# A change to a kernel

A Trainium2 kernel in raw Bass for eight cores. Each change is traced through the code before it is run; then its result is given, and at the end why.

## The inputs

From the reference program:

~~~python
kernel_name = 'mk_seq_preln_d1_jaxref_2048_7141a3'
~~~

The reference program's inputs, by name, type and shape, before any split over the cores:

~~~text
L0_attn_x: float32 [1, 16384, 2048]
L0_attn_W: float32 [2048, 2048]
L0_attn_lam_logit: float32 [4]
L0_attn_eta: float32 [4]
L0_attn_gamma: float32 [2048]
L0_attn_beta: float32 [2048]
L0_ffn_SU_ug: float32 [2048]
L0_ffn_SU_dp: float32 [8192]
L0_ffn_Wscale_ug: float32 [16384]
L0_ffn_Wscale_dp: float32 [2048]
L0_ffn_W_up: float32 [8192, 2048]
L0_ffn_W_gate: float32 [8192, 2048]
L0_ffn_W_down: float32 [2048, 8192]
~~~

## The kernel

This version passes the check below. Parts that the changes do not touch are left out, as marked.

~~~python
import numpy as np
import contextlib
import concourse.bass as bass
import concourse.mybir as mybir
from concourse.bass_utils import run_bass_kernel_spmd
F32 = mybir.dt.float32
BF16 = mybir.dt.bfloat16
AF = mybir.ActivationFunctionType
ALU = mybir.AluOpType
AX = mybir.AxisListType
NCORE = 8
T = 2048
D = 2048
J = 8192
TC = T // 128
# ... lines 16 to 21 stand in the diff
    nc = bass.Bass("TRN2", target_bir_lowering=False)
# ... lines 23 to 31 stand in the diff
    betain = nc.dram_tensor("betain", [1, D], F32, kind="ExternalInput")
    suugin = nc.dram_tensor("suugin", [1, D], F32, kind="ExternalInput")
    sudpin = nc.dram_tensor("sudpin", [64, 128], F32, kind="ExternalInput")
    wsupin = nc.dram_tensor("wsupin", [64, 128], F32, kind="ExternalInput")
    wsgin = nc.dram_tensor("wsgin", [64, 128], F32, kind="ExternalInput")
    wsdpin = nc.dram_tensor("wsdpin", [1, D], F32, kind="ExternalInput")
# ... lines 38 to 40 left out
    tmsin = nc.dram_tensor("tmsin", [128, 128], F32, kind="ExternalInput")
    mgein = nc.dram_tensor("mgein", [128, 128], F32, kind="ExternalInput")
    riotain = nc.dram_tensor("riotain", [128, 4], F32, kind="ExternalInput")
    grid4in = nc.dram_tensor("grid4in", [4, 128], F32, kind="ExternalInput")
    expoin = nc.dram_tensor("expoin", [128, PREV], F32, kind="ExternalInput")
# ... lines 46 to 55 stand in the diff
    def sb(stack, name, shape, dt=F32):
        return stack.enter_context(nc.sbuf_tensor(name, shape, dt))
    def ps(stack, name, shape, dt=F32):
        return stack.enter_context(nc.psum_tensor(name, shape, dt))
    s_const = sem("s_const")
# ... lines 61 to 78 stand in the diff
    pe_xt = sem("pe_xt")
    pe_bc = sem("pe_bc")
    pe_mrow = sem("pe_mrow")
    pe_z = sem("pe_z")
    pe_h = sem("pe_h")
# ... lines 84 to 91 stand in the diff
    dv_lam = sem("dv_lam")
    dv_scal = sem("dv_scal")
    dv_row = sem("dv_row")
# ... lines 95 to 100 left out
    dv_bc = sem("dv_bc")
# ... lines 102 to 104 left out
    dv_carry = sem("dv_carry")
    dv_x2 = sem("dv_x2")
# ... lines 107 to 113 stand in the diff
    ac_step = sem("ac_step")
    ac_sq = sem("ac_sq")
    ac_rs = sem("ac_rs")
    ac_w4 = sem("ac_w4")
    ac_xt = sem("ac_xt")
    ac_z = sem("ac_z")
# ... lines 120 to 126 stand in the diff
    tms_s = sb(top, "tms_s", [128, 128], F32)
    mge_s = sb(top, "mge_s", [128, 128], F32)
    riota_s = sb(top, "riota_s", [128, 4], F32)
    grid4_s = sb(top, "grid4_s", [4, 128], F32)
    consts = sb(top, "consts", [128, 8], F32)
# ... lines 132 to 137 left out
    bmf = sb(top, "bmf", [128, 128], F32)
    cscr = sb(top, "cscr", [128, 128], F32)
    clcoef = sb(top, "clcoef", [128, 4], BF16)
    aloc = sb(top, "aloc", [4, 128], BF16)
    amc = [sb(top, f"amc{i}", [4, 128], BF16) for i in range(2)]
# ... lines 143 to 204 stand in the diff
        pe.wait_ge(ac_lam, 3)
        pe.matmul(pstat[:, 0:4], onesr[0:1, :], srow[0:1, 4:8], start=True, stop=True)
        pe.matmul(pstat[:, 4:8], onesr[0:1, :], srow[0:1, 8:12], start=True, stop=True)
        for i in range(4):
            ins = pe.transpose(pstat[0:4, 8 + i:9 + i], srow[0:1, 4 * i:4 * i + 4],
                               i128f_s[0:1, 0:1])
        ins.then_inc(pe_scal, 1)
        pe.wait_ge(dv_scal, 3)
        for i in range(3):
            pe.wait_ge(s_row, 16 * (i + 1))
            if i:
                pe.wait_ge(dv_row, i)
            pe.transpose(pstat[:, 64 * i:64 * i + 64], rowload[0:64, :],
                         i128f_s[0:64, 0:64]).then_inc(pe_row, 1)
        for k in range(PREV):
            b = k % 2
            pe.wait_ge(dv_cast, k + 1)
            for c in range(DC):
                x0 = (3 + b) * D + c * 128
                ins = pe.matmul(pp2[:, 4 * c:4 * c + 4], wzT_s[:, x0:x0 + 128], w4b[b][:, :],
                                start=(k == 0 and c == 0), stop=(k == PREV - 1 and c == DC - 1))
            ins.then_inc(pe_pp, 1)
# ... lines 227 to 236 left out
        pe.wait_ge(s_rowb, 32)
        pe.wait_ge(dv_row, 3)
        for i, row in enumerate((gam_b, bet_b)):
            for s in range(4):
                if 4 * i + s:
                    pe.wait_ge(dv_bc, 4 * i + s)
                pe.matmul(pstat[:, 0:512], onesb[0:1, :], row[0:1, s * 512:(s + 1) * 512],
                          start=True, stop=True).then_inc(pe_bc, 1)
        pe.wait_ge(dv_bc, 8)
        pe.wait_ge(dv_pev, 1)
        pe.wait_ge(s_wz, 16 * DC)
        for s in range(4):
            if s:
                pe.wait_ge(dv_m, s)
            for c in range(DC):
                ins = pe.matmul(pstat[0:4, 0:512], pprev_bf[:, 4 * c:4 * c + 4],
                                wzT_s[:, c * D + s * 512:c * D + (s + 1) * 512],
                                start=(c == 0), stop=(c == DC - 1))
            ins.then_inc(pe_mrow, 1)
        pe.wait_ge(dv_m, 4)
        for j in range(TC):
            b = j % 2
            for hh in range(2):
                n = 2 * j + hh
                pe.wait_ge(ac_xt, (j + 1) * DC)
# ... lines 262 to 265 left out
                for c in range(DC):
                    for s in range(2):
                        e0 = c * D + hh * 1024 + s * 512
                        ins = pe.matmul(pz2[hh][:, s * 512:(s + 1) * 512],
# ... lines 270 to 272 left out
                ins.then_inc(pe_z, 1)
# ... lines 274 to 277 left out
                if n == 0:
                    pe.wait_ge(ac_xt, TC * DC)
                for s in range(2):
# ... lines 281 to 284 left out
                    ins = pe.matmul(ph2[hh][:, q], amc[b][:, :], marow[0:4, e],
                                    start=False, stop=True)
                ins.then_inc(pe_h, 1)
                for s in range(2):
                    e = slice(hh * 1024 + s * 512, hh * 1024 + (s + 1) * 512)
                    ins = pe.matmul(pz2[hh][0:4, s * 512:(s + 1) * 512], clcoef[:, :], zbf[:, e],
                                    start=True, stop=True)
                ins.then_inc(pe_cl, 1)
        pe.wait_ge(s_row, 64)
        pe.wait_ge(dv_hev, 2 * TC)
        pe.wait_ge(dv_carry, 2 * TC)
        for s in range(4):
            if s:
                pe.wait_ge(dv_bc, 8 + s)
            pe.matmul(pH[0][:, 0:512], onesr[0:1, :], su_b[0:1, s * 512:(s + 1) * 512],
                      start=True, stop=True).then_inc(pe_bc, 1)
        pe.wait_ge(dv_bc, 12)
        for j in range(TC):
            pe.wait_ge(dv_u, j + 1)
            for c in range(DC):
# ... lines 305 to 307 left out
                pe.transpose(ptB[c % 2][:, 0:128], HhB[j % 2][:, c * 128:(c + 1) * 128],
                             i128b_s[:, :]).then_inc(pe_ut, 1)
        pe.wait_ge(ac_ut, TC * DC)
        for n in range(4 * DC):
            if n >= 2:
                pe.wait_ge(ac_uh, n - 1)
# ... lines 314 to 370 stand in the diff
        def step(ins):
            steps[0] += 1
            ins.then_inc(dv_step, 1)
        def wait_step():
            dv.wait_ge(dv_step, steps[0])
# ... lines 376 to 391 left out
        dv.memset(onesb[:, :], 1.0).then_inc(dv_set, 1)
        dv.memset(carry[:, :], 0.0).then_inc(dv_set, 1)
        dv.memset(carry_bf[:, :], 0.0).then_inc(dv_set, 1)
# ... lines 395 to 399 left out
        dv.tensor_scalar_mul(srow[0:1, 12:16], srow[0:1, 4:8], 128.0).then_inc(dv_lam, 1)
        dv.wait_ge(pe_scal, 1)
# ... lines 402 to 411 stand in the diff
            wait_step()
            dv.tensor_scalar(cscr[:, :], tms_s[:, :], lnlam_b[:, k:k + 1], None,
                             ALU.mult).then_inc(dv_ex, 1)
            dv.wait_ge(ac_ex, k + 1)
            step(dv.tensor_scalar(cscr[:, :], cscr[:, :], eta_b[:, k:k + 1], None, ALU.mult))
# ... lines 417 to 429 left out
        dv.tensor_scalar(a4t[:, :], a4t[:, :], scol[0:4, 1:2], None, ALU.mult).then_inc(dv_ex, 1)
# ... lines 431 to 433 left out
        for k in range(PREV):
# ... lines 435 to 443 left out
            dv.tensor_scalar(w4f[:, :], lnlam_b[:, :], expo_s[:, k:k + 1], None,
                             ALU.mult).then_inc(dv_w4, 1)
# ... lines 446 to 467 left out
            if j >= 2:
                dv.wait_ge(pe_xt, (j - 1) * DC)
            else:
                dv.wait_ge(pe_pp, k)
            dv.tensor_scalar(Hh[g][:, :], G[g][:, :], statc[:, 1:2], statc[:, 4:5],
                             ALU.add, ALU.mult).then_inc(dv_xn, 1)
        dv.wait_ge(pe_pp, PREV)
        dv.tensor_copy(pprev_bf[:, :], pp2[:, 0:64]).then_inc(dv_pev, 1)
        for i, row in enumerate((gam_b, bet_b)):
            for s in range(4):
                dv.wait_ge(pe_bc, 4 * i + s + 1)
# ... lines 479 to 497 left out
        for j in range(TC):
            b, sp = j % 2, 8 * (j % 2)
            for hh in range(2):
# ... lines 501 to 503 left out
                if j >= 2:
                    dv.wait_ge(dv_x2, j - 1)
                dv.tensor_copy(hb2[b][:, half], ph2[hh][:, :]).then_inc(dv_hev, 1)
# ... lines 507 to 510 left out
                dv.tensor_copy(carry_bf[0:4, half], carry[0:4, half]).then_inc(dv_carry, 1)
# ... lines 512 to 526 left out
            dv.tensor_add(G[b][:, :], hb2[b][:, :], G[b][:, :]).then_inc(dv_x2, 1)
        su_scale = 1.0 / (SCALE * float(np.sqrt(D)))
        for s in range(4):
            dv.wait_ge(pe_bc, 8 + s + 1)
            dv.tensor_scalar_mul(su_b[:, s * 512:(s + 1) * 512], pH[0][:, 0:512],
                                 su_scale).then_inc(dv_bc, 1)
        dv.wait_ge(dv_bc, 12)
        for j in range(TC):
# ... lines 535 to 540 left out
            if j >= 2:
                dv.wait_ge(pe_ut, (j - 1) * DC)
# ... lines 543 to 549 left out
            for dist in (1, 2, 4, 8):
                q, g = dist * 128, DC // (2 * dist)
                vv = HhB[b][:, :].rearrange("p (g two q) -> p g two q", two=2, q=q)
# ... lines 553 to 555 left out
                step(dv.tensor_sub(vv[:, :, 1, :], vv[:, :, 0, :], vv[:, :, 1, :]))
                wait_step()
                if dist < 8:
                    step(dv.tensor_copy(vv[:, :, 0, :], t))
                    wait_step()
# ... lines 561 to 630 stand in the diff
        def rstd(sp):
            stats[0] += 1
# ... lines 633 to 637 left out
            ac.activation(statc[:, sp + 4:sp + 5], statc[:, sp + 4:sp + 5], AF.Exp,
                          scale=consts[:, 2:3]).then_inc(ac_rs, 1)
        ac.wait_ge(s_const, 16 * 11)
        ac.wait_ge(dv_set, 8)
        ac.activation(srow[0:1, 0:4], srow[0:1, 0:4], AF.Exp,
                      scale=consts[0:1, 3:4]).then_inc(ac_lam, 1)
# ... lines 644 to 654 left out
        for k in range(PREV):
# ... lines 656 to 679 left out
            for c in range(DC):
                ac.wait_ge(pe_xt, j * DC + c + 1)
# ... lines 682 to 686 left out
        for j in range(TC):
            b, sp = j % 2, 8 * (j % 2)
            for hh in range(2):
# ... lines 690 to 693 left out
                ac.copy(zbf[:, hh * 1024:(hh + 1) * 1024], pz2[hh][:, :]).then_inc(ac_z, 1)
# ... lines 695 to 699 left out
            if j >= 2:
                ac.wait_ge(dv_x2, j - 1)
# ... lines 702 to 704 left out
        for j in range(TC):
            b, sp = j % 2, 8 * (j % 2)
            ac.wait_ge(s_g[b], 16 * (16 + j // 2 + 1))
            ac.wait_ge(ac_sq, stats[0])
            if j < 2:
# ... lines 710 to 716 stand in the diff
                ac.wait_ge(pe_ut, j * DC + c + 1)
                ac.copy(uT_s[:, c * T + j * 128:c * T + (j + 1) * 128],
                        ptB[c % 2][:, 0:128]).then_inc(ac_ut, 1)
        for n in range(4 * DC):
# ... lines 721 to 738 stand in the diff
                         (grid4_s, grid4in), (expo_s, expoin), (pmask_s, pmaskin)):
            sy.dma_start(out=dst[:, :], in_=src[:, :]).then_inc(s_const, 16)
        sy.dma_start(out=srow[0:1, 0:4], in_=lamlog[:, :]).then_inc(s_const, 16)
        sy.dma_start(out=srow[0:1, 8:12], in_=etain[:, :]).then_inc(s_const, 16)
        sy.dma_start(out=rowload[:, :], in_=sudpin[:, :]).then_inc(s_row, 16)
        sy.wait_ge(dv_row, 1)
        sy.dma_start(out=rowload[:, :], in_=wsupin[:, :]).then_inc(s_row, 16)
        sy.wait_ge(pe_row, 2)
        sy.dma_start(out=rowload[:, :], in_=wsgin[:, :]).then_inc(s_row, 16)
        for j in range(TC):
            if j >= 2:
                sy.wait_ge(ac_xt, (j - 1) * DC)
            sy.dma_start(out=G[j % 2][:, :],
                         in_=xown[j * 128:(j + 1) * 128, :]).then_inc(s_g[j % 2], 16)
        for j in range(TC):
# ... lines 754 to 758 left out
            sy.dma_start(out=G[b][:, :], in_=xown[j * 128:(j + 1) * 128, :]).then_inc(s_g[b], 16)
            sy.wait_ge(dv_x2, j + 1)
            sy.dma_start(out=x2_dram[j * 128:(j + 1) * 128, :],
                         in_=G[b][:, :]).then_inc(s_x2st[b], 16)
        sy.wait_ge(pe_h, 2 * TC)
        sy.dma_start(out=su_b[0:1, :], in_=suugin[:, :]).then_inc(s_row, 16)
        for j in range(TC):
            b = j % 2
            sy.wait_ge(s_x2st[b], 16 * 8)
            if j >= 2:
# ... lines 769 to 835 stand in the diff
        for k in range(PREV):
            if k >= 3:
                gp.wait_ge(ac_w4, k - 2)
                gp.wait_ge(dv_cast, k - 2)
# ... lines 840 to 842 left out
            if k % 10 == 9 and c <= 15:
                gp.dma_start(out=wzT_s[:, c * D:(c + 1) * D],
                             in_=wzT[c * 128:(c + 1) * 128, :]).then_inc(s_wz, 16)
        gp.wait_ge(pe_pp, PREV)
        gp.wait_ge(ac_w4, PREV)
        gp.wait_ge(dv_cast, PREV)
# ... lines 849 to 878 stand in the diff
    blk.scalar(act_program)
    blk.sync(sp_program)
    blk.gpsimd(pool_program)
    top.close()
# ... lines 883 to 889 left out
def kernel(**inputs):
# ... lines 891 to 900 left out
    ws_dp = np.asarray(inputs["L0_ffn_Wscale_dp"]).reshape(1, D)
    W_up = np.asarray(inputs["L0_ffn_W_up"])
    W_gate = np.asarray(inputs["L0_ffn_W_gate"])
    W_down = np.asarray(inputs["L0_ffn_W_down"])
# ... lines 905 to 913 stand in the diff
    ti = np.arange(128, dtype=np.float32)
    tms = (ti[None, :] - ti[:, None]).astype(np.float32)
    mge = (ti[None, :] >= ti[:, None]).astype(np.float32)
# ... lines 917 to 923 stand in the diff
        "wsupin": np.ascontiguousarray(ws_ug[:J].reshape(64, 128)).astype(np.float32),
        "wsgin": np.ascontiguousarray(ws_ug[J:].reshape(64, 128)).astype(np.float32),
        "wsdpin": ws_dp.astype(np.float32),
# ... lines 927 to 931 left out
    for c in range(NCORE):
        tau = np.arange(128, dtype=np.float64)[:, None]
        jj = np.arange(PREV, dtype=np.float64)[None, :]
# ... lines 935 to 949 left out
~~~

## The check

Each version is built for the chip and then run in the instruction-level simulator with its race detector on. The run must end, and the outputs must be finite and agree with the reference within bounds. A version can fail by a data race, a semaphore race, a deadlock, NaN or inf, wrong values, a read of memory that it has not written, or a refusal by the build. The simulator fills memory that was never written with NaN and refuses most reads of bytes that still belong to an earlier tile.

## Change 1, to the kernel above

~~~diff
--- before.py
+++ after.py
@@ -16,6 +16,8 @@
 DC = D // 128
 JC = J // 128
 PREV = (NCORE - 1) * TC
+NB = D // 64
+NS = 4 * JC
 EPS = 1e-5
 SCALE = 64.0
 def build_nc():
@@ -23,9 +25,8 @@
     xfull = nc.dram_tensor("xfull", [PREV * 128, D], F32, kind="ExternalInput")
     xown = nc.dram_tensor("xown", [T, D], F32, kind="ExternalInput")
     wzT = nc.dram_tensor("wzT", [D, D], F32, kind="ExternalInput")
-    wupT = nc.dram_tensor("wupT", [D, J], F32, kind="ExternalInput")
-    wgateT = nc.dram_tensor("wgateT", [D, J], F32, kind="ExternalInput")
-    wdnT = nc.dram_tensor("wdnT", [J, D], F32, kind="ExternalInput")
+    wug = nc.dram_tensor("wug", [2 * JC, 128, DC * 128], F32, kind="ExternalInput")
+    wdn = nc.dram_tensor("wdn", [NB, 128, JC * 64], F32, kind="ExternalInput")
     lamlog = nc.dram_tensor("lamlog", [1, 4], F32, kind="ExternalInput")
     etain = nc.dram_tensor("etain", [1, 4], F32, kind="ExternalInput")
     gammain = nc.dram_tensor("gammain", [1, D], F32, kind="ExternalInput")
@@ -46,10 +47,8 @@
     pmaskin = nc.dram_tensor("pmaskin", [128, PREV], F32, kind="ExternalInput")
     yout = nc.dram_tensor("yout", [T, D], F32, kind="ExternalOutput")
     x2_dram = nc.dram_tensor("x2_dram", [T, D], F32, kind="Internal")
-    wup_bf = nc.dram_tensor("wup_bf", [D, J], BF16, kind="Internal")
-    wgate_bf = nc.dram_tensor("wgate_bf", [D, J], BF16, kind="Internal")
-    v_dram = nc.dram_tensor("v_dram", [J, T], BF16, kind="Internal")
-    v2_dram = nc.dram_tensor("v2_dram", [J, T], BF16, kind="Internal")
+    v_dram = nc.dram_tensor("v_dram", [4, 128, JC, 512], BF16, kind="Internal")
+    wdh_dram = nc.dram_tensor("wdh_dram", [NB, 128, JC, 64], BF16, kind="Internal")
     top = contextlib.ExitStack()
     def sem(name):
         return top.enter_context(nc.semaphore(name))
@@ -61,18 +60,18 @@
     s_row = sem("s_row")
     s_g = [sem("s_g0"), sem("s_g1")]
     s_x2st = [sem("s_x2st0"), sem("s_x2st1")]
-    s_slab = [sem("s_slab0"), sem("s_slab1")]
+    s_wst = [sem(f"s_wst{i}") for i in range(3)]
+    s_wdn = sem("s_wdn")
+    s_wdh = sem("s_wdh")
     s_vst = [sem("s_vst0"), sem("s_vst1")]
-    s_vq = [sem("s_vq0"), sem("s_vq1")]
-    s_v2st = [sem("s_v2st0"), sem("s_v2st1")]
-    s_v2sl = [sem("s_v2sl0"), sem("s_v2sl1")]
-    s_ep = [sem("s_ep0"), sem("s_ep1")]
-    s_y = [sem("s_y0"), sem("s_y1")]
+    s_vp = [sem(f"s_vp{i}") for i in range(8)]
+    s_wr = [sem(f"s_wr{i}") for i in range(8)]
+    s_wsd = sem("s_wsd")
+    s_x2 = [sem(f"s_x2{i}") for i in range(8)]
+    s_y = [sem(f"s_y{i}") for i in range(8)]
     s_rowb = sem("s_rowb")
     s_px = [sem("s_px0"), sem("s_px1"), sem("s_px2")]
     s_wz = sem("s_wz")
-    s_wbf = sem("s_wbf")
-    s_dn = [sem("s_dn0"), sem("s_dn1")]
     pe_scal = sem("pe_scal")
     pe_row = sem("pe_row")
     pe_pp = sem("pe_pp")
@@ -84,8 +83,10 @@
     pe_cl = sem("pe_cl")
     pe_ut = sem("pe_ut")
     pe_uh = sem("pe_uh")
-    pe_ug = sem("pe_ug")
-    pe_vh = sem("pe_vh")
+    pe_gate = sem("pe_gate")
+    pe_up = sem("pe_up")
+    pe_wh = sem("pe_wh")
+    pe_q = sem("pe_q")
     pe_dn = sem("pe_dn")
     dv_step = sem("dv_step")
     dv_set = sem("dv_set")
@@ -107,7 +108,10 @@
     dv_u = sem("dv_u")
     dv_v = sem("dv_v")
     dv_bf = sem("dv_bf")
-    dv_acc = sem("dv_acc")
+    dv_raw = sem("dv_raw")
+    dv_wh = sem("dv_wh")
+    dv_vsc = sem("dv_vsc")
+    dv_t = sem("dv_t")
     dv_y = sem("dv_y")
     ac_lam = sem("ac_lam")
     ac_ex = sem("ac_ex")
@@ -120,7 +124,8 @@
     ac_ut = sem("ac_ut")
     ac_uh = sem("ac_uh")
     ac_sil = sem("ac_sil")
-    ac_vh = sem("ac_vh")
+    ac_wc = sem("ac_wc")
+    ac_wh = sem("ac_wh")
     h128_s = sb(top, "h128_s", [128, 128], BF16)
     i128f_s = sb(top, "i128f_s", [128, 128], F32)
     i128b_s = sb(top, "i128b_s", [128, 128], BF16)
@@ -143,62 +148,73 @@
     a4t = sb(top, "a4t", [4, 128], F32)
     rowload = sb(top, "rowload", [64, 128], F32)
     sudpT = sb(top, "sudpT", [128, 64], F32)
+    vscT = sb(top, "vscT", [128, 64], F32)
     wsupT = sb(top, "wsupT", [128, 64], F32)
     wsgT = sb(top, "wsgT", [128, 64], F32)
-    marow = sb(top, "marow", [4, D], BF16)
-    carry = sb(top, "carry", [4, D], F32)
-    carry_bf = sb(top, "carry_bf", [4, D], BF16)
     pprev_bf = sb(top, "pprev_bf", [128, 64], BF16)
     expo_s = sb(top, "expo_s", [128, PREV], F32)
     pmask_s = sb(top, "pmask_s", [128, PREV], F32)
     statc = sb(top, "statc", [128, 16], F32)
     w4f = sb(top, "w4f", [128, 4], F32)
     w4b = [sb(top, f"w4b{i}", [128, 4], BF16) for i in range(2)]
-    G = [sb(top, f"G{i}", [128, D], F32) for i in range(2)]
     onesb = sb(top, "onesb", [1, 128], BF16)
     with contextlib.ExitStack() as st:
         ptA = [ps(st, f"ptA{i}", [128, 1024], BF16) for i in range(2)]
         pstat = ps(st, "pstat", [128, 512])
         pp2 = ps(st, "pp2", [128, 512])
+    K = 1024
+    arena = nc.sbuf_base
+    def at(name, shape, dt, off):
+        return nc.alloc_sbuf_tensor_at(name, shape, dt, offset=arena + off)
+    wzT_s = at("wzT_s", [128, DC * D], BF16, 0)
+    xlnT_s = at("xlnT_s", [128, DC * T], BF16, 64 * K)
+    gam_b = at("gam_b", [128, D], BF16, 128 * K)
+    bet_b = at("bet_b", [128, D], BF16, 132 * K)
+    zbf = at("zbf", [128, D], BF16, 136 * K)
+    hb2 = [at(f"hb{i}", [128, D], F32, (140 + 8 * i) * K) for i in range(2)]
+    Hh = [at(f"H{i}", [128, D], BF16, (156 + 4 * i) * K) for i in range(2)]
+    sqA = at("sqA", [128, 1024], BF16, 164 * K)
+    marow = at("marow", [4, D], BF16, 166 * K)
+    carry = at("carry", [4, D], F32, 170 * K)
+    carry_bf = at("carry_bf", [4, D], BF16, 178 * K)
+    G = [at(f"G{i}", [128, D], F32, (182 + 8 * i) * K) for i in range(2)]
+    uT_s = at("uT_s", [128, DC * T], BF16, 0)
+    HhB = [at(f"HB{i}", [128, D], BF16, (104 + 4 * i) * K) for i in range(2)]
+    G2h = at("G2h", [128, 1024], F32, 112 * K)
+    su_b = at("su_b", [128, D], F32, 116 * K)
+    btmp = at("btmp", [128, 1024], BF16, 124 * K)
+    sqB = at("sqB", [128, D], BF16, 128 * K)
+    win = at("win", [128, JC * 64], F32, 64 * K)
+    wbp = at("wbp", [128, JC * 64], BF16, 80 * K)
+    wbq = at("wbq", [128, JC * 64], BF16, 88 * K)
+    wbf = [at(f"wbf{i}", [128, JC * 64], BF16, (96 + 8 * i) * K) for i in range(2)]
+    who = at("who", [128, JC * 64], BF16, 112 * K)
+    wst = [at(f"wst{i}", [128, DC * 128], F32, (144 + 8 * i) * K) for i in range(3)]
+    wcb = [at(f"wcb{i}", [128, DC * 128], BF16, (168 + 4 * i) * K) for i in range(4)]
+    vch = [at(f"vch{i}", [128, T], BF16, (184 + 4 * i) * K) for i in range(2)]
+    silb = [at(f"silb{i}", [128, 512], F32, (192 + 2 * i) * K) for i in range(2)]
+    vb = [at(f"vb{i}", [128, JC * 512], BF16, (64 - 64 * i) * K) for i in range(2)]
+    wr = [at(f"wr{i}", [128, 8 * 4 * 64], BF16, (128 + 4 * i) * K) for i in range(8)]
+    xe = [at(f"xe{i}", [128, 512], F32, (160 + 2 * i) * K) for i in range(8)]
+    ye = [at(f"ye{i}", [128, 512], F32, (176 + 2 * i) * K) for i in range(4)]
+    wsd_b = at("wsd_b", [128, D], F32, 184 * K)
     with contextlib.ExitStack() as st:
-        wzT_s = sb(st, "wzT_s", [128, DC * D], BF16)
-        xlnT_s = sb(st, "xlnT_s", [128, DC * T], BF16)
-        gam_b = sb(st, "gam_b", [128, D], BF16)
-        bet_b = sb(st, "bet_b", [128, D], BF16)
-        zbf = sb(st, "zbf", [128, D], BF16)
-        hb2 = [sb(st, f"hb{i}", [128, D], F32) for i in range(2)]
-        Hh = [sb(st, f"H{i}", [128, D], BF16) for i in range(2)]
-        sqA = sb(st, "sqA", [128, 1024], BF16)
         ph2 = [ps(st, f"ph{i}", [128, 1024]) for i in range(2)]
         pz2 = [ps(st, f"pz{i}", [128, 1024]) for i in range(2)]
     with contextlib.ExitStack() as st:
-        uT_s = sb(st, "uT_s", [128, DC * T], BF16)
-        HhB = [sb(st, f"HB{i}", [128, D], BF16) for i in range(2)]
-        G2h = sb(st, "G2h", [128, 1024], F32)
-        su_b = sb(st, "su_b", [128, D], F32)
-        wslab = [sb(st, f"wslab{i}", [128, 16 * 256], BF16) for i in range(2)]
-        gslab = [sb(st, f"gslab{i}", [128, 16 * 256], BF16) for i in range(2)]
-        btmp = sb(st, "btmp", [128, 1024], BF16)
-        silb2 = sb(st, "silb2", [128, 1024], F32)
-        vtmp2 = sb(st, "vtmp2", [128, 1024], F32)
-        vchB = [sb(st, f"vchB{i}", [128, T], BF16) for i in range(2)]
-        with contextlib.ExitStack() as st2:
-            ptB = [ps(st2, f"ptB{i}", [128, 1024], BF16) for i in range(2)]
-            pH = [ps(st2, f"pH{i}", [128, 512]) for i in range(2)]
-        pu = [ps(st, f"pu{i}", [128, 1024]) for i in range(2)]
-        pg = [ps(st, f"pg{i}", [128, 1024]) for i in range(2)]
+        ptB = [ps(st, f"ptB{i}", [128, 1024], BF16) for i in range(2)]
+        pH = [ps(st, f"pH{i}", [128, 512]) for i in range(2)]
     with contextlib.ExitStack() as st:
-        vq = [sb(st, f"vq{i}", [128, JC * 256], BF16) for i in range(2)]
-        btmp2 = sb(st, "btmp2", [128, 32 * 256], BF16)
-        pq = [ps(st, f"pq{i}", [128, 512]) for i in range(2)]
-    with contextlib.ExitStack() as st:
-        accs = [sb(st, f"acc{i}", [128, TC * 512], F32) for i in range(2)]
-        v2sl = [sb(st, f"v2sl{i}", [128, 8 * T], BF16) for i in range(2)]
-        wdsl = [sb(st, f"wdsl{i}", [128, 8 * 512], BF16) for i in range(2)]
-        ep = [sb(st, f"ep{i}", [128, 512], F32) for i in range(2)]
-        wsdp_b = sb(st, "wsdp_b", [128, D], BF16)
-        pd = [ps(st, f"pd{i}", [128, 512]) for i in range(4)]
-    pep = pd[3]
+        bank = [ps(st, f"bank{i}", [128, 512]) for i in range(8)]
+    pu = [bank[0], bank[2], bank[4]]
+    pg = [bank[1], bank[3], bank[5]]
+    pw = [bank[6], bank[7]]
+    pd = [[bank[2], bank[3], bank[6], bank[7]], [bank[0], bank[1], bank[4], bank[5]]]
+    def wr_mov(i, k):
+        return wr[i][:, :].rearrange("p (b c d) -> p b c d", b=8, c=4)[:, :, k, :]
+    def wh_product(n, part):
+        b, k = (n - 7) // 5, (n - 7) % 5
+        return 8 * b + 2 * k + part if 0 <= b < NB and k < 4 else None
     def own_after(k):
         return k // 7 if k % 7 == 6 else None
     def pe_program(pe):
@@ -314,57 +330,57 @@
             u0 = (n // 4) * T + (n % 4) * 512
             pe.matmul(pH[n % 2][:, 0:512], h128_s[:, :], uT_s[:, u0:u0 + 512],
                       start=True, stop=True).then_inc(pe_uh, 1)
+        def wh_matmul(n, part):
+            m = wh_product(n, part)
+            if m is None:
+                return
+            b, i = m // 8, m % 8
+            pe.wait_ge(dv_wh, b + 1)
+            if m >= 2:
+                pe.wait_ge(ac_wh, m - 1)
+            pe.matmul(pw[part][:, :], h128_s[:, :], wbf[b % 2][:, i * 512:(i + 1) * 512],
+                      start=True, stop=True).then_inc(pe_wh, 1)
         pe.wait_ge(ac_uh, 4 * DC)
-        for jc in range(JC):
-            w, jj = jc // 2, jc % 2
-            pe.wait_ge(s_slab[w % 2], 16 * 32 * (w // 2 + 1))
-            for hh in range(2):
-                n = 2 * jc + hh
-                if n >= 2:
-                    pe.wait_ge(dv_v, n - 1)
-                for dst, slab in ((pu[hh], wslab[w % 2]), (pg[hh], gslab[w % 2])):
-                    for c in range(DC):
-                        w0 = c * 256 + jj * 128
-                        for s in range(2):
-                            u0 = c * T + hh * 1024 + s * 512
-                            ins = pe.matmul(dst[:, s * 512:(s + 1) * 512], slab[:, w0:w0 + 128],
-                                            uT_s[:, u0:u0 + 512],
-                                            start=(c == 0), stop=(c == DC - 1))
-                ins.then_inc(pe_ug, 1)
-        pe.wait_ge(dv_v, 2 * JC)
-        for e in range(8):
-            p = e % 2
-            pe.wait_ge(s_vq[p], 16 * 8 * (e // 2 + 1))
-            for c in range(JC):
-                n = e * JC + c
-                if n >= 2:
-                    pe.wait_ge(ac_vh, n - 1)
-                pe.matmul(pq[c % 2][:, 0:256], h128_s[:, :], vq[p][:, c * 256:(c + 1) * 256],
-                          start=True, stop=True).then_inc(pe_vh, 1)
-        pe.wait_ge(s_rowb, 48)
-        pe.wait_ge(ac_vh, 8 * JC)
-        for s in range(4):
-            if s:
-                pe.wait_ge(dv_bc, 12 + s)
-            pe.matmul(pd[0][:, :], onesb[0:1, :], wsdp_b[0:1, s * 512:(s + 1) * 512],
-                      start=True, stop=True).then_inc(pe_bc, 1)
-        pe.wait_ge(dv_bc, 16)
-        for g in range(32):
-            p = g % 2
-            pe.wait_ge(s_v2sl[p], 16 * 4 * (g // 2 + 1))
-            pe.wait_ge(s_dn[p], 16 * 12 * (g // 2 + 1))
-            for t in range(TC):
-                n = g * TC + t
-                if t >= 3:
-                    pe.wait_ge(dv_acc, n - 2)
-                elif g:
-                    pe.wait_ge(dv_acc, n - t - 1 - (TC - 1 - t) % 3 + 1)
-                for jj in range(8):
-                    ins = pe.matmul(pd[t % 3][:, :],
-                                    v2sl[p][:, jj * T + t * 128:jj * T + (t + 1) * 128],
-                                    wdsl[p][:, jj * 512:(jj + 1) * 512],
-                                    start=(jj == 0), stop=(jj == 7))
-                ins.then_inc(pe_dn, 1)
+        for n in range(NS):
+            jc, g, r = n // 4, n % 4, n % 3
+            w = 2 * (jc % 2)
+            if g == 0:
+                pe.wait_ge(ac_wc, 4 * jc + 4)
+            if n >= 3:
+                pe.wait_ge(dv_v, n - 2)
+            for c in range(DC):
+                ins = pe.matmul(pg[r][:, :], wcb[w + 1][:, c * 128:(c + 1) * 128],
+                                uT_s[:, c * T + g * 512:c * T + (g + 1) * 512],
+                                start=(c == 0), stop=(c == DC - 1))
+            ins.then_inc(pe_gate, 1)
+            wh_matmul(n, 0)
+            for c in range(DC):
+                ins = pe.matmul(pu[r][:, :], wcb[w][:, c * 128:(c + 1) * 128],
+                                uT_s[:, c * T + g * 512:c * T + (g + 1) * 512],
+                                start=(c == 0), stop=(c == DC - 1))
+            ins.then_inc(pe_up, 1)
+            wh_matmul(n, 1)
+        pe.wait_ge(ac_wh, 8 * NB)
+        for grp in range(16):
+            tb, dq = grp // 4, grp % 4
+            if grp == 0:
+                pe.wait_ge(dv_v, NS - 2)
+            elif grp == 1:
+                pe.wait_ge(dv_v, NS)
+            else:
+                pe.wait_ge(dv_t, 4 * (grp - 1))
+            for quad in range(16):
+                n = grp * 16 + quad
+                if dq == 0 and quad % 2 == 0:
+                    pe.wait_ge(s_vp[quad // 2], 16 * (tb + 1))
+                pe.wait_ge(s_wr[n % 8], 16 * (n // 8 + 1))
+                for k in range(4):
+                    c = quad * 4 + k
+                    for t in range(4):
+                        ins = pe.matmul(pd[grp % 2][t][:, :],
+                                        vb[tb % 2][:, c * 512 + t * 128:c * 512 + (t + 1) * 128],
+                                        wr_mov(n % 8, k), start=(c == 0), stop=(c == JC - 1))
+                ins.then_inc(pe_q, 1)
     def dve_program(dv):
         steps = [0]
         stats = [0]
@@ -402,10 +418,12 @@
         dv.tensor_copy(lnlam_b[:, :], pstat[:, 0:4]).then_inc(dv_scal, 1)
         dv.tensor_copy(eta_b[:, :], pstat[:, 4:8]).then_inc(dv_scal, 1)
         dv.tensor_copy(scol[0:4, 0:4], pstat[0:4, 8:12]).then_inc(dv_scal, 1)
-        for i, (dst, k) in enumerate(((sudpT, 1.0 / (SCALE * float(np.sqrt(J)))),
+        for i, (dst, k) in enumerate(((sudpT, 1.0),
                                       (wsupT, SCALE), (wsgT, SCALE))):
             dv.wait_ge(pe_row, i + 1)
             dv.tensor_scalar_mul(dst[:, :], pstat[:, 64 * i:64 * i + 64], k).then_inc(dv_row, 1)
+        dv.wait_ge(dv_row, 3)
+        dv.tensor_mul(vscT[:, :], wsupT[:, :], sudpT[:, :]).then_inc(dv_vsc, 1)
         step(dv.memset(bmf[:, :], 0.0))
         dv.wait_ge(dv_scal, 3)
         for k in range(4):
@@ -561,70 +579,62 @@
                 else:
                     dv.tensor_copy(vv[:, :, 0, :], t).then_inc(dv_u, 1)
                     dv.wait_ge(dv_u, j + 1)
-        for jc in range(JC):
-            for hh in range(2):
-                n = 2 * jc + hh
-                dv.wait_ge(ac_sil, n + 1)
-                if n:
-                    dv.wait_ge(dv_v, n)
-                if jc >= 2:
-                    dv.wait_ge(s_vst[jc % 2], 16 * (jc // 2))
-                step(dv.scalar_tensor_tensor(vtmp2[:, :], pu[hh][:, :], wsupT[:, jc:jc + 1],
-                                             silb2[:, :], ALU.mult, ALU.mult))
-                wait_step()
-                dv.tensor_scalar(vchB[jc % 2][:, hh * 1024:(hh + 1) * 1024], vtmp2[:, :],
-                                 sudpT[:, jc:jc + 1], None, ALU.mult).then_inc(dv_v, 1)
-        for e in range(8):
-            p = e % 2
-            dv.wait_ge(ac_vh, (e + 1) * JC)
-            for dist in (1, 2, 4, 8, 16, 32):
-                q, g = dist * 256, JC // (2 * dist)
-                vv = vq[p][:, :].rearrange("q (g two q2) -> q g two q2", two=2, q2=q)
-                t = btmp2[:, 0:g * q].rearrange("q (g q2) -> q g q2", q2=q)
-                step(dv.tensor_add(t, vv[:, :, 0, :], vv[:, :, 1, :]))
-                wait_step()
-                step(dv.tensor_sub(vv[:, :, 1, :], vv[:, :, 0, :], vv[:, :, 1, :]))
-                wait_step()
-                if dist < 32:
-                    step(dv.tensor_copy(vv[:, :, 0, :], t))
-                    wait_step()
-                else:
-                    dv.tensor_copy(vv[:, :, 0, :], t).then_inc(dv_bf, 1)
-                    dv.wait_ge(dv_bf, e + 1)
-        for s in range(4):
-            dv.wait_ge(pe_bc, 12 + s + 1)
-            dv.tensor_scalar_mul(wsdp_b[:, s * 512:(s + 1) * 512], pd[0][:, :],
-                                 SCALE).then_inc(dv_bc, 1)
-        dv.wait_ge(dv_bc, 16)
-        dv.wait_ge(s_v2st[0], 16 * 8 * 4)
-        dv.wait_ge(s_v2st[1], 16 * 8 * 4)
-        def epilogue(ihq):
-            for t in range(TC):
-                n = ihq * TC + t
-                acc = accs[ihq % 2][:, t * 512:(t + 1) * 512]
-                dv.wait_ge(s_ep[t % 2], 16 * (n // 2 + 1))
-                if n:
-                    dv.wait_ge(dv_y, n)
-                dv.wait_ge(dv_acc, (ihq * 8 + 7) * TC + t + 1)
-                step(dv.tensor_mul(pep[:, :], acc, wsdp_b[:, ihq * 512:(ihq + 1) * 512]))
-                wait_step()
-                dv.tensor_add(ep[t % 2][:, :], ep[t % 2][:, :], pep[:, :]).then_inc(dv_y, 1)
-        for ihq in range(4):
-            for sg in range(8):
-                for t in range(TC):
-                    n = (ihq * 8 + sg) * TC + t
-                    acc = accs[ihq % 2][:, t * 512:(t + 1) * 512]
-                    dv.wait_ge(pe_dn, n + 1)
-                    if sg == 0:
-                        if ihq >= 2:
-                            dv.wait_ge(dv_y, (ihq - 1) * TC)
-                        dv.tensor_copy(acc, pd[t % 3][:, :]).then_inc(dv_acc, 1)
-                    else:
-                        dv.wait_ge(dv_acc, n - TC + 1)
-                        dv.tensor_add(acc, acc, pd[t % 3][:, :]).then_inc(dv_acc, 1)
-                if sg == 2 and ihq > 0:
-                    epilogue(ihq - 1)
-        epilogue(3)
+        def halves(buf, dist):
+            vv = buf[:, :].rearrange("p (g two q) -> p g two q", two=2, q=dist * 64)
+            return vv[:, :, 0, :], vv[:, :, 1, :]
+        def wh_op(b, k):
+            lvl, sub = k // 2, k % 2
+            src = (win, wbp, wbq, wbp, wbq, wbp)[lvl]
+            dst = (wbp, wbq, wbp, wbq, wbp, wbf[b % 2])[lvl]
+            lo, hi = halves(src, 1 << lvl)
+            out = halves(dst, 1 << lvl)[sub]
+            if sub == 0:
+                if lvl == 0:
+                    dv.wait_ge(s_wdn, 16 * (b + 1))
+                if lvl == 5 and b >= 2:
+                    dv.wait_ge(pe_wh, 8 * (b - 1))
+                if b or lvl:
+                    dv.wait_ge(dv_bf, 12 * b + 2 * lvl)
+                dv.tensor_add(out, lo, hi).then_inc(dv_bf, 1)
+            elif lvl == 0:
+                dv.tensor_sub(out, lo, hi).then_inc(dv_raw, 1)
+                dv.wait_ge(dv_raw, b + 1)
+                dv.sem_inc(dv_bf, 1)
+            elif lvl == 5:
+                dv.tensor_sub(out, lo, hi).then_inc(dv_wh, 1)
+                dv.wait_ge(dv_wh, b + 1)
+                dv.sem_inc(dv_bf, 1)
+            else:
+                dv.tensor_sub(out, lo, hi).then_inc(dv_bf, 1)
+        dv.wait_ge(pe_ut, TC * DC)
+        dv.wait_ge(dv_vsc, 1)
+        for n in range(NS):
+            jc, g, r = n // 4, n % 4, n % 3
+            dv.wait_ge(ac_sil, n + 1)
+            dv.wait_ge(pe_up, n + 1)
+            if g == 0 and jc >= 2:
+                dv.wait_ge(s_vst[jc % 2], 16 * (jc // 2))
+            dv.scalar_tensor_tensor(vch[jc % 2][:, g * 512:(g + 1) * 512], pu[r][:, :],
+                                    vscT[:, jc:jc + 1], silb[n % 2][:, :],
+                                    ALU.mult, ALU.mult).then_inc(dv_v, 1)
+            if n // 5 < NB:
+                for k in ((0,), (1,), (2, 3, 4), (5, 6, 7), (8, 9, 10, 11))[n % 5]:
+                    wh_op(n // 5, k)
+        dv.wait_ge(s_wsd, 16)
+        for grp in range(16):
+            dq = grp % 4
+            dv.wait_ge(pe_q, 16 * (grp + 1))
+            for t in range(4):
+                n = 4 * grp + t
+                if n >= 4:
+                    dv.wait_ge(dv_y, n - 3)
+                dv.tensor_mul(ye[t][:, :], pd[grp % 2][t][:, :],
+                              wsd_b[:, dq * 512:(dq + 1) * 512]).then_inc(dv_t, 1)
+            for t in range(4):
+                n = 4 * grp + t
+                dv.wait_ge(dv_t, n + 1)
+                dv.wait_ge(s_x2[n % 8], 16 * (n // 8 + 1))
+                dv.tensor_add(xe[n % 8][:, :], xe[n % 8][:, :], ye[t][:, :]).then_inc(dv_y, 1)
     def act_program(ac):
         steps = [0]
         stats = [0]
@@ -710,7 +720,7 @@
                 ac.wait_ge(dv_x2, TC)
             else:
                 ac.wait_ge(dv_u, j - 1)
-            ac.activation(vchB[0][:, :], G[b][:, :], AF.Square,
+            ac.activation(sqB[:, :], G[b][:, :], AF.Square,
                           accum_out=statc[:, sp + 2:sp + 3]).then_inc(ac_sq, 1)
             rstd(sp)
             for c in range(DC):
@@ -721,18 +731,60 @@
             u0 = (n // 4) * T + (n % 4) * 512
             ac.wait_ge(pe_uh, n + 1)
             ac.copy(uT_s[:, u0:u0 + 512], pH[n % 2][:, 0:512]).then_inc(ac_uh, 1)
-        for n in range(2 * JC):
-            jc = n // 2
-            ac.wait_ge(pe_ug, n + 1)
-            if n:
-                ac.wait_ge(dv_v, n)
-            ac.activation(silb2[:, :], pg[n % 2][:, :], AF.Silu,
+        def cast(jc, part):
+            i, h = 2 * jc + part // 2, part % 2
+            ac.wait_ge(s_wst[i % 3], 16 * (i // 3 + 1))
+            if jc >= 2:
+                ac.wait_ge(pe_up, 4 * (jc - 1))
+            ac.copy(wcb[i % 4][:, h * 1024:(h + 1) * 1024],
+                    wst[i % 3][:, h * 1024:(h + 1) * 1024]).then_inc(ac_wc, 1)
+        def wh_out(n, part):
+            m = wh_product(n, part)
+            if m is None:
+                return
+            b, i = m // 8, m % 8
+            ac.wait_ge(pe_wh, m + 1)
+            if b and i == 0:
+                ac.wait_ge(s_wdh, 16 * b)
+            ac.mul(who[:, i * 512:(i + 1) * 512], pw[part][:, :],
+                   1.0 / float(np.sqrt(J))).then_inc(ac_wh, 1)
+        ac.wait_ge(dv_u, TC)
+        for part in range(4):
+            cast(0, part)
+        for n in range(NS):
+            jc, g = n // 4, n % 4
+            ac.wait_ge(pe_gate, n + 1)
+            if n >= 2:
+                ac.wait_ge(dv_v, n - 1)
+            ac.activation(silb[n % 2][:, :], pg[n % 3][:, :], AF.Silu,
                           scale=wsgT[:, jc:jc + 1]).then_inc(ac_sil, 1)
-        for e in range(8):
-            for c in range(JC):
-                ac.wait_ge(pe_vh, e * JC + c + 1)
-                ac.copy(vq[e % 2][:, c * 256:(c + 1) * 256],
-                        pq[c % 2][:, 0:256]).then_inc(ac_vh, 1)
+            wh_out(n, 0)
+            if jc + 1 < JC:
+                cast(jc + 1, g)
+            wh_out(n, 1)
+        def load_x2(n):
+            tb, dq, t = n // 16, n // 4 % 4, n % 4
+            r = (tb * 4 + t) * 128
+            if n >= 8:
+                ac.wait_ge(s_y[n % 8], 16 * (n // 8))
+            ac.dma_start(out=xe[n % 8][:, :],
+                         in_=x2_dram[r:r + 128, dq * 512:(dq + 1) * 512]).then_inc(s_x2[n % 8], 16)
+        ac.wait_ge(pe_up, NS)
+        ac.wait_ge(ac_wc, NS)
+        for n in range(8):
+            load_x2(n)
+        for n in range(64):
+            tb, dq, t = n // 16, n // 4 % 4, n % 4
+            r = (tb * 4 + t) * 128
+            ac.wait_ge(dv_y, n + 1)
+            ac.dma_start(out=yout[r:r + 128, dq * 512:(dq + 1) * 512],
+                         in_=xe[n % 8][:, :]).then_inc(s_y[n % 8], 16)
+            if n % 4 == 3 and n + 8 < 64 + 4:
+                for k in range(n + 5, n + 9):
+                    if 8 <= k < 64:
+                        load_x2(k)
+        for i in range(8):
+            ac.wait_ge(s_y[i], 16 * 8)
     def sp_program(sy):
         for dst, src in ((h128_s, h128in), (i128f_s, i128fin), (i128b_s, i128bin),
                          (tms_s, tmsin), (mge_s, mgein), (riota_s, riotain),
@@ -769,67 +821,61 @@
                 sy.wait_ge(dv_u, j - 1)
             sy.dma_start(out=G[b][:, :],
                          in_=x2_dram[j * 128:(j + 1) * 128, :]).then_inc(s_g[b], 16)
-        def slab(w):
-            for dst, src in ((wslab[w % 2], wup_bf), (gslab[w % 2], wgate_bf)):
-                for c in range(DC):
-                    sy.dma_start(out=dst[:, c * 256:(c + 1) * 256],
-                                 in_=src[c * 128:(c + 1) * 128, w * 256:(w + 1) * 256]
-                                 ).then_inc(s_slab[w % 2], 16)
-        sy.wait_ge(s_wbf, 16 * 32)
-        slab(0)
-        for jc in range(JC):
-            w = jc // 2
-            if jc % 2 == 0 and w + 1 < JC // 2:
-                if w >= 1:
-                    sy.wait_ge(pe_ug, 4 * w)
-                slab(w + 1)
-            sy.wait_ge(dv_v, 2 * jc + 2)
-            sy.dma_start(out=v_dram[jc * 128:(jc + 1) * 128, :],
-                         in_=vchB[jc % 2][:, :]).then_inc(s_vst[jc % 2], 16)
+        def load_w(i):
+            if i >= 3:
+                sy.wait_ge(ac_wc, 2 * (i - 2))
+            sy.dma_start(out=wst[i % 3][:, :], in_=wug[i, :, :]).then_inc(s_wst[i % 3], 16)
+        def load_v(tb, p):
+            sy.dma_start(out=vb[tb % 2][:, p * 4096:(p + 1) * 4096],
+                         in_=v_dram[tb, :, p * 8:(p + 1) * 8, :].rearrange("q c t -> q (c t)")
+                         ).then_inc(s_vp[p], 16)
+        def load_wr(n):
+            dq, quad = n // 16 % 4, n % 16
+            sy.dma_start(out=wr[n % 8][:, :].rearrange("q (b k) -> q b k", b=8),
+                         in_=wdh_dram[dq * 8:(dq + 1) * 8, :, quad * 4:(quad + 1) * 4, :]
+                         .rearrange("b q c d -> q b (c d)")).then_inc(s_wr[n % 8], 16)
+        sy.wait_ge(dv_x2, TC)
+        sy.dma_start(out=win[:, :], in_=wdn[0, :, :]).then_inc(s_wdn, 16)
+        for i in range(3):
+            load_w(i)
+        for n in range(NS):
+            if n % 2 == 0 and n // 2 + 3 < 2 * JC:
+                load_w(n // 2 + 3)
+            if n % 5 == 2 and n // 5 + 1 < NB:
+                sy.wait_ge(dv_raw, n // 5 + 1)
+                sy.dma_start(out=win[:, :], in_=wdn[n // 5 + 1, :, :]).then_inc(s_wdn, 16)
+            if n == 180:
+                sy.wait_ge(s_wdh, 16 * NB)
+                for m in range(4):
+                    load_wr(m)
+            if n >= 184 and n % 8 == 0:
+                p = (n - 184) // 8
+                if p < 5:
+                    sy.wait_ge(s_vst[0], 16 * 20)
+                    sy.wait_ge(s_vst[1], 16 * 20)
+                    load_v(0, p)
+            if n == 208 or n == 240:
+                p = 5 if n == 208 else 6
+                sy.wait_ge(s_vst[0], 16 * 4 * (p + 1))
+                sy.wait_ge(s_vst[1], 16 * 4 * (p + 1))
+                load_v(0, p)
+        sy.wait_ge(ac_wc, NS)
+        for m in range(4, 8):
+            load_wr(m)
         sy.wait_ge(s_vst[0], 16 * 32)
         sy.wait_ge(s_vst[1], 16 * 32)
-        for e in range(8):
-            p = e % 2
-            if e >= 2:
-                sy.wait_ge(s_v2st[p], 16 * 8 * (e // 2))
-            for cg in range(8):
-                src = v_dram[cg * 1024:(cg + 1) * 1024, e * 256:(e + 1) * 256]
-                dst = vq[p][:, cg * 2048:(cg + 1) * 2048]
-                sy.dma_start(out=dst.rearrange("q (c t) -> q c t", t=256),
-                             in_=src.rearrange("(c q) t -> q c t", q=128)).then_inc(s_vq[p], 16)
-            sy.wait_ge(dv_bf, e + 1)
-            for cg in range(8):
-                dst = v2_dram[cg * 1024:(cg + 1) * 1024, e * 256:(e + 1) * 256]
-                src = vq[p][:, cg * 2048:(cg + 1) * 2048]
-                sy.dma_start(out=dst.rearrange("(c q) t -> q c t", q=128),
-                             in_=src.rearrange("q (c t) -> q c t", t=256)).then_inc(s_v2st[p], 16)
-        def epilogue(ihq):
-            cols = slice(ihq * 512, (ihq + 1) * 512)
-            for t in range(TC):
-                n, b = ihq * TC + t, t % 2
-                if n >= 2:
-                    sy.wait_ge(s_y[b], 16 * (n // 2))
-                sy.dma_start(out=ep[b][:, :],
-                             in_=x2_dram[t * 128:(t + 1) * 128, cols]).then_inc(s_ep[b], 16)
-                sy.wait_ge(dv_y, n + 1)
-                sy.dma_start(out=yout[t * 128:(t + 1) * 128, cols],
-                             in_=ep[b][:, :]).then_inc(s_y[b], 16)
-        sy.wait_ge(s_v2st[0], 16 * 8 * 4)
-        sy.wait_ge(s_v2st[1], 16 * 8 * 4)
-        for ihq in range(4):
-            for sg in range(8):
-                g = ihq * 8 + sg
-                if g >= 2:
-                    sy.wait_ge(pe_dn, (g - 1) * TC)
-                for jj in range(4):
-                    r = (sg * 8 + jj) * 128
-                    sy.dma_start(out=v2sl[g % 2][:, jj * T:(jj + 1) * T],
-                                 in_=v2_dram[r:r + 128, :]).then_inc(s_v2sl[g % 2], 16)
-                if sg == 2 and ihq > 0:
-                    epilogue(ihq - 1)
-        epilogue(3)
-        sy.wait_ge(s_y[0], 16 * 32)
-        sy.wait_ge(s_y[1], 16 * 32)
+        load_v(0, 7)
+        sy.wait_ge(dv_v, NS)
+        sy.wait_ge(ac_sil, NS)
+        sy.dma_start(out=wsd_b[:, :], in_=wsdpin[0:1, :].broadcast_to([128, D])).then_inc(s_wsd, 16)
+        for n in range(8, 256):
+            tb, q = n // 64, n % 64
+            sy.wait_ge(pe_q, n - 7)
+            load_wr(n)
+            if tb < 3 and q >= 16 and q % 4 == 0 and q < 48:
+                if tb and q == 16:
+                    sy.wait_ge(pe_q, 64 * tb)
+                load_v(tb + 1, (q - 16) // 4)
     def pool_program(gp):
         gp.dma_start(out=gam_b[0:1, :], in_=gammain[:, :]).then_inc(s_rowb, 16)
         gp.dma_start(out=bet_b[0:1, :], in_=betain[:, :]).then_inc(s_rowb, 16)
@@ -849,30 +895,21 @@
         for c in range(5):
             gp.dma_start(out=wzT_s[:, c * D:(c + 1) * D],
                          in_=wzT[c * 128:(c + 1) * 128, :]).then_inc(s_wz, 16)
-        for dst, src in ((wup_bf, wupT), (wgate_bf, wgateT)):
-            for c in range(DC):
-                gp.dma_start(out=dst[c * 128:(c + 1) * 128, :],
-                             in_=src[c * 128:(c + 1) * 128, :]).then_inc(s_wbf, 16)
-        gp.wait_ge(pe_vh, 8 * JC)
-        gp.wait_ge(dv_bf, 8)
-        gp.wait_ge(s_v2st[0], 16 * 8 * 4)
-        gp.wait_ge(s_v2st[1], 16 * 8 * 4)
-        gp.dma_start(out=wsdp_b[0:1, :], in_=wsdpin[:, :]).then_inc(s_rowb, 16)
-        for g in range(32):
-            ihq, sg = g // 8, g % 8
-            if g >= 2:
-                gp.wait_ge(pe_dn, (g - 1) * TC)
-            for jj in range(4, 8):
-                r = (sg * 8 + jj) * 128
-                gp.dma_start(out=v2sl[g % 2][:, jj * T:(jj + 1) * T],
-                             in_=v2_dram[r:r + 128, :]).then_inc(s_dn[g % 2], 16)
-            for jj in range(8):
-                r = (sg * 8 + jj) * 128
-                gp.dma_start(out=wdsl[g % 2][:, jj * 512:(jj + 1) * 512],
-                             in_=wdnT[r:r + 128, ihq * 512:(ihq + 1) * 512]
-                             ).then_inc(s_dn[g % 2], 16)
-        gp.wait_ge(s_dn[0], 16 * 12 * 16)
-        gp.wait_ge(s_dn[1], 16 * 12 * 16)
+        for n in range(NS):
+            if n % 4 == 3:
+                jc = n // 4
+                gp.wait_ge(dv_v, n + 1)
+                gp.dma_start(out=v_dram[:, :, jc, :].rearrange("b q t -> q b t"),
+                             in_=vch[jc % 2][:, :].rearrange("q (b t) -> q b t", b=4)
+                             ).then_inc(s_vst[jc % 2], 16)
+            if n >= 11 and (n - 11) % 5 == 0 and (n - 11) // 5 < NB:
+                b = (n - 11) // 5
+                gp.wait_ge(ac_wh, 8 * (b + 1))
+                gp.dma_start(out=wdh_dram[b, :, :, :].rearrange("q c d -> q (c d)"),
+                             in_=who[:, :]).then_inc(s_wdh, 16)
+        gp.wait_ge(s_wdh, 16 * NB)
+        gp.wait_ge(s_vst[0], 16 * 32)
+        gp.wait_ge(s_vst[1], 16 * 32)
     blk = top.enter_context(nc.Block())
     blk.tensor(pe_program)
     blk.vector(dve_program)
@@ -905,9 +942,12 @@
     xf = np.ascontiguousarray(x.reshape(NCORE * T, D))
     xprev = np.ascontiguousarray(xf[:PREV * 128, :])
     wzT = np.ascontiguousarray(W.T)
-    wupT = np.ascontiguousarray(W_up.T)
-    wgateT = np.ascontiguousarray(W_gate.T)
-    wdnT = np.ascontiguousarray(W_down.T)
+    def by_j(w):
+        return w.reshape(JC, 128, DC, 128).transpose(0, 3, 2, 1).reshape(JC, 128, DC * 128)
+    wug = np.ascontiguousarray(np.stack([by_j(W_up), by_j(W_gate)], axis=1)
+                               ).reshape(2 * JC, 128, DC * 128)
+    wdn = np.ascontiguousarray(W_down.reshape(NB, 64, JC, 128).transpose(0, 3, 2, 1)
+                               ).reshape(NB, 128, JC * 64)
     h128 = (_hadamard(128)).astype(ml_dtypes.bfloat16)
     i128b = np.eye(128, dtype=np.float32).astype(ml_dtypes.bfloat16)
     i128f = np.eye(128, dtype=np.float32)
@@ -917,7 +957,7 @@
     riota = np.repeat((127.0 - ti)[:, None], 4, axis=1).astype(np.float32)
     grid4 = np.repeat(ti[None, :], 4, axis=0).astype(np.float32)
     common = {
-        "wzT": wzT, "wupT": wupT, "wgateT": wgateT, "wdnT": wdnT,
+        "wzT": wzT, "wug": wug, "wdn": wdn,
         "lamlog": lam_logit.astype(np.float32), "etain": eta.astype(np.float32),
         "gammain": gamma.astype(np.float32), "betain": beta.astype(np.float32),
         "suugin": su_ug.astype(np.float32), "sudpin": su_dp.astype(np.float32),
~~~

### Trace

1. Hunks in order.
 - Constants NB=32, NS=256.
 - DRAM: `wug`, `wdn` replace three weights; `v_dram` [4,128,64,512]; `wdh_dram`; the bf16 copies and `v2_dram` go.
 - Semaphores: s_wst×3, s_wdn, s_wdh, s_vp×8, s_wr×8, s_wsd, s_x2×8, s_y×8, pe_gate, pe_up, pe_wh, pe_q, dv_raw, dv_wh, dv_vsc, dv_t, ac_wc, ac_wh.
 - SBUF: `vscT`; an arena at fixed offsets with overlays. PSUM: bank0..7 as pu, pg, pw, pd.
 - PE: gate/up loop with interleaved Hadamard products, then 16 down groups.
 - DVE: `sudpT` factor 1.0, `vscT`, butterflies of W_down, new epilogue.
 - ACT: sqB, casts, `who`, x2 loads and y stores. SP: weight, v and wr loads. Pool: v and wdh stores. Host: `by_j`, `wdn`.

2. Does the arena fit? Its phase A list is 64+64+4+4+4+16+8+2+4+8+4+16 = 198 KiB, ending with G1 at 198. The old phase A peak was the same tensors, with marow, carry, carry_bf and G in the outer stack: also 198 KiB. Growth is `vscT`, 256 bytes. Lines 132-137 are left out, so no full total; `arena = nc.sbuf_base` is read after the last `sb(top, ...)`, so constants lie below it if that name is the running allocation point, which no printed line shows.

3. Does the early load of win and wst hit live data? SP: `sy.wait_ge(dv_x2, TC)`, then win (64-80) over xlnT_s and wst0..2 (144-168) over hb, H, sqA, part of marow. dv_x2=16 follows dv_hev, which follows pe_h; z matmuls precede h on PE, and TensorE matmuls complete in program order, as the Trainium skill's PSUM page states. hb2 is last read by that x2 add. Phase B tensors sit at 0-64, 104-126, 128-132, 182-198: disjoint. The uses of sqA are left out.

4. ACT writes wcb (168-184) over carry and G0's head after `ac.wait_ge(dv_u, TC)`; G was read by ACT itself and by DVE before dv_u. DVE writes vch (184-192) over G: it follows its own phase B, which needed ACT's statistics. wbf1 (104-112) lies over HhB, whose PE readers are covered by `dv.wait_ge(pe_ut, TC * DC)`. who (112-120) lies over G2h and su_b, both finished by dv_u 16.

5. Gate/up ring of three. n=0: bank1 then bank0, after ac_uh 64. n=3 reuses bank1/0 after dv_v 1; DVE tile 0 had waited ac_sil 1 and pe_up 1, so both banks are read. n=255: r=0, wait dv_v 253, tile 252 done. silb[n%2] is rewritten after dv_v n-1, tile n-2 done. Closed.

6. Casts: jc=0 gives i=0 (up, wcb0) and i=1 (gate, wcb1); PE takes `wcb[w + 1]` for pg and `wcb[w]` for pu, matching `np.stack([by_j(W_up), by_j(W_gate)], axis=1)`. jc=2 rewrites wcb0 after pe_up 4, tiles 0..3 done. load_w(3) waits ac_wc 2, both halves of wst0 cast. Last count: 4·64=256=NS.

7. Is there a cycle among PE, ACT, SP? PE at n=4jc needs ac_wc 4jc+4, given by ACT at n=4jc-1 after pe_gate 4jc; its cast needs pe_up 4(jc-1), long past. SP at n has loaded i to about n/2+3, ahead of ACT's need. At n=5b+2 SP waits dv_raw b+1, from DVE tile 5b+1, whose casts need i up to (5b+4)/2, already loaded. No cycle.

8. Butterfly for b=0: lvl 0 win→wbp, 1 wbp→wbq, 2 wbq→wbp, 3 →wbq, 4 →wbp, 5 →wbf0. dv_bf counts 12 per b: ten op increments plus two `sem_inc`. Could `sem_inc` run before its op ends? Each follows `dv.wait_ge(dv_raw, b + 1)` or the dv_wh wait, so it cannot. Each level waits 12b+2lvl, exactly all earlier increments, so no other set can meet it. win is reloaded after dv_raw; the add before it is earlier in a queue the skill calls strict FIFO. At b=2, lvl 5 waits pe_wh 8: the products of b=0 are over.

9. Products: n=7 gives b=0, m=0,1; n=10 m=6,7; n=11 k=4, none; n=12 m=8. wbf0 was made at n=4. pw[part] is reused at m after ac_wh m-1. Last: b=31, n=162..165. ACT at b=1, i=0 waits s_wdh 16; Pool stores b=0 at n=11 after dv_v 12 and ac_wh 8. DVE tile 11 needs only PE tile 11 and ACT silu 11, both before ACT's wait at n=12. General b: store b-1 stands at Pool n=5b+6, needing at most dv_v 5b+7. No cycle. One store is in flight, so s_wdh is unambiguous.

10. v stores: vch[jc%2] is rewritten after s_vst 16·(jc//2), serial per semaphore. Loads into vb0: n=184 onward, p=0..4, wait 20 stores per parity, jc up to 39; p=5 waits 24 (jc 47), p=6 waits 28 (jc 55), p=7 waits 32. Regions 64-120 are the butterfly buffers and who, dead after `sy.wait_ge(s_wdh, 16 * NB)` at n=180. That wait needs Pool n=166; SP has issued to i=93, enough for it.

11. Other late overlays. wr0..3 (128-144) lie over gam_b, zbf, hb0, sqB, dead. wr4..7 (144-160) go over wst after ac_wc 256. xe (160-176) follow pe_up 256 and ac_wc 256 on ACT. ye (176-184) follow pe_q. wsd_b (184-192) lies over vch after s_vst 32 and dv_v 256. vb1 lies over uT_s and loads after pe_q 9.

12. Down groups: grp 0 takes banks 2,3,6,7 after dv_v 254: tile 253 (r=1, banks 2,3) is read, tiles 254 and 255 hold 4,5 and 0,1; pw is freed by ac_wh 256. grp 1 waits dv_v 256. grp 2 waits dv_t 4. Four accumulations lie in four banks, one start each at c=0, so no zero region is shared.

13. vb reuse: load_v(2,0) at n=80 waits pe_q 64, then vb0 is free. s_vp[p] second load at n=16+4p waits pe_q 9+4p, beyond quad 2p, so PE's first wait has passed. wr[n%8] is reused after pe_q n-7.

14. Epilogue: ye[t] rewritten after dv_y n-3; the add waits dv_t n+1 and s_x2. ACT at n=3 loads 8..11 after s_y[0..3] 16; n=55 loads 60..63; rows (tb·4+t)·128 agree with vb's token slice. All 64 stores are awaited.

15. Legality: `scalar_tensor_tensor` has one PSUM input; SP and ACT DMAs keep the dtype (fp32 to fp32, bf16 to bf16). `wr_mov` gives [128, 8, 64] against a [128, 512] output: 512 elements both; whether the builder compares shapes is not printed. `broadcast_to` only repeats a source.

16. Values: old scale 1/(64·√J) on v and 64 on the output cancel; new 1/√J sits on `who`. Hadamard matrices are symmetric, so moving them onto W_down is exact. bf16 rounding now falls on weights at each level, as it did on v.

17. Forecast: no ordering hole was found. The riskiest new access is vb0's load over the butterfly buffers, closed by `sy.wait_ge(s_wdh, 16 * NB)` at n=180. What remains is builder acceptance of the new forms. A pass is expected.

Verdict before the run: it passes the check (chance of passing: 83 in 100).

### Result

The version passed the check. It also gave the right result on a Trainium2 chip.

## Why change 1 passed

A near version deadlocked:

~~~text
DeadlockException: Deadlock detected!
simulate(): machine quiescent with 5 timeline(s) still parked — deadlock:
  Core 0: PE waits for ACT, ACT waits for PE.
  Core 0: PE is stuck at I-5010 (EventSemaphore, just before kernel.py:360): ac_wh (Sem204) is 0 and must be >= 1. ACT I-27305 (Activation, kernel.py:758) would add 1, but comes 7 instructions after I-27298, where ACT is stuck; 255 more instructions would add to it.
  Core 0: ACT is stuck at I-27298 (EventSemaphore, just before kernel.py:748): pe_gate (Sem162) is 7 and must be >= 8. PE I-5028 (Matmult, kernel.py:346) would add 1, but comes 18 instructions after I-5010, where PE is stuck; 248 more instructions would add to it.
[cut]
~~~

From that version to this one (the hunks that bear on the fault; one other is left out):

~~~diff
--- before.py
+++ after.py
@@ -213,11 +213,7 @@
     def wr_mov(i, k):
         return wr[i][:, :].rearrange("p (b c d) -> p b c d", b=8, c=4)[:, :, k, :]
-    def wh_products(s):
-        out = []
-        for lag, first, last in ((6, 0, 3), (7, 3, 6), (8, 6, 8)):
-            if s >= lag and (s - lag) % 5 == 0 and (s - lag) // 5 < NB:
-                b = (s - lag) // 5
-                out += [8 * b + i for i in range(first, last)]
-        return out
+    def wh_product(n, part):
+        b, k = (n - 7) // 5, (n - 7) % 5
+        return 8 * b + 2 * k + part if 0 <= b < NB and k < 4 else None
     def own_after(k):
         return k // 7 if k % 7 == 6 else None
@@ -335,4 +331,14 @@
             pe.matmul(pH[n % 2][:, 0:512], h128_s[:, :], uT_s[:, u0:u0 + 512],
                       start=True, stop=True).then_inc(pe_uh, 1)
+        def wh_matmul(n, part):
+            m = wh_product(n, part)
+            if m is None:
+                return
+            b, i = m // 8, m % 8
+            pe.wait_ge(dv_wh, b + 1)
+            if m >= 2:
+                pe.wait_ge(ac_wh, m - 1)
+            pe.matmul(pw[part][:, :], h128_s[:, :], wbf[b % 2][:, i * 512:(i + 1) * 512],
+                      start=True, stop=True).then_inc(pe_wh, 1)
         pe.wait_ge(ac_uh, 4 * DC)
         for n in range(NS):
@@ -348,4 +354,5 @@
                                 start=(c == 0), stop=(c == DC - 1))
             ins.then_inc(pe_gate, 1)
+            wh_matmul(n, 0)
             for c in range(DC):
                 ins = pe.matmul(pu[r][:, :], wcb[w][:, c * 128:(c + 1) * 128],
@@ -353,11 +360,5 @@
                                 start=(c == 0), stop=(c == DC - 1))
             ins.then_inc(pe_up, 1)
-            for m in wh_products(n):
-                b, i = m // 8, m % 8
-                pe.wait_ge(dv_wh, b + 1)
-                if m >= 2:
-                    pe.wait_ge(ac_wh, m - 1)
-                pe.matmul(pw[m % 2][:, :], h128_s[:, :], wbf[b % 2][:, i * 512:(i + 1) * 512],
-                          start=True, stop=True).then_inc(pe_wh, 1)
+            wh_matmul(n, 1)
         pe.wait_ge(ac_wh, 8 * NB)
         for grp in range(16):
@@ -738,4 +739,14 @@
             ac.copy(wcb[i % 4][:, h * 1024:(h + 1) * 1024],
                     wst[i % 3][:, h * 1024:(h + 1) * 1024]).then_inc(ac_wc, 1)
+        def wh_out(n, part):
+            m = wh_product(n, part)
+            if m is None:
+                return
+            b, i = m // 8, m % 8
+            ac.wait_ge(pe_wh, m + 1)
+            if b and i == 0:
+                ac.wait_ge(s_wdh, 16 * b)
+            ac.mul(who[:, i * 512:(i + 1) * 512], pw[part][:, :],
+                   1.0 / float(np.sqrt(J))).then_inc(ac_wh, 1)
         ac.wait_ge(dv_u, TC)
         for part in range(4):
@@ -748,14 +759,8 @@
             ac.activation(silb[n % 2][:, :], pg[n % 3][:, :], AF.Silu,
                           scale=wsgT[:, jc:jc + 1]).then_inc(ac_sil, 1)
+            wh_out(n, 0)
             if jc + 1 < JC:
                 cast(jc + 1, g)
-            if n:
-                for m in wh_products(n - 1):
-                    b, i = m // 8, m % 8
-                    ac.wait_ge(pe_wh, m + 1)
-                    if b and i == 0:
-                        ac.wait_ge(s_wdh, 16 * b)
-                    ac.mul(who[:, i * 512:(i + 1) * 512], pw[m % 2][:, :],
-                           1.0 / float(np.sqrt(J))).then_inc(ac_wh, 1)
+            wh_out(n, 1)
         def load_x2(n):
             tb, dq, t = n // 16, n // 4 % 4, n % 4
~~~

PE and ACT run separate in-order streams, so a PE wait on `ac_wh` must be met by an ACT instruction that needs nothing PE issues later; this follows from the code.

In the near version, `wh_products` at tile 6 returns m=0, 1, 2, and PE issues them back to back after the up matmuls. Product 2 reuses `pw[0]`, so it waits for `ac_wh` 1. ACT drained `wh_products(n - 1)`, so product 0 was drained in ACT's tile 7, after `pe_gate` 8, which PE gives only in tile 7. The message shows both ends: `ac_wh` "is 0 and must be >= 1", `pe_gate` "is 7 and must be >= 8".

Here `wh_product` gives at most two products per tile, one per bank, and `wh_out(n, part)` drains them in the same tile. Product 2 comes at n=8 and waits for `ac_wh` 1 from ACT's tile 7. That needs `pe_gate` 8 and `pe_wh` 1, both earlier on PE. Product 3 waits for `ac_wh` 2, which also needs cast(2, 3), held only by `s_wst` and `pe_up` 4. Each later product likewise waits on a drain whose PE inputs precede it.

The trace in hindsight. Step 9 decided most: it unrolled `wh_product` and placed Pool's stores against ACT's `s_wdh` waits. It states `pw[part]` "is reused at m after ac_wh m-1" but never places ACT's drain relative to `pe_gate`, the cycle that stopped the near version; step 7's search for a cycle covers only `ac_wc`, `dv_raw` and the weight loads. 

Step 2 rested on left-out lines 132-137 and on an unprinted meaning of `nc.sbuf_base`, and step 3 left the uses of `sqA` open. The pass settles the space and the builder's acceptance of step 15's `wr_mov` operand and `broadcast_to`. The right result on a chip is stated by the result itself.

To carry over. When PE work whose PSUM banks ACT must drain is woven into a tile loop, check for each reuse of a bank that the ACT drain it waits on comes before any ACT wait on a later PE tile.
